# A change to a kernel

A Trainium2 kernel in raw Bass. Each change is traced through the code before it is run; then its result is given, and at the end why.

## The inputs

From the reference program:

~~~python
kernel_name = 'mk_recurrent_d1_jaxref_r4_85f685'
_drawn_inputs = setup_inputs
def setup_inputs(seed: int=0):
    np.random.seed(seed)
    _w = jnp.asarray
    def _L0_attn_setup():
        import jax, jax.numpy as jnp
        import numpy as np
        B, S, D, H = (2, 512, 512, 16)
        HD = D // H
        NEG = jnp.float32(-1000000000.0)
        key = jax.random.key(seed)
        ks = jax.random.split(key, 6)
        slopes = np.array([2 ** (-8.0 * (i + 1) / H) for i in range(H)], dtype=np.float32)
        return {'hidden_states': jax.random.normal(ks[0], (B, S, D), jnp.float32), 'qkv_w': jax.random.normal(ks[1], (3 * D, D), jnp.float32) * (1.0 / np.sqrt(D)), 'qkv_b': jax.random.normal(ks[2], (3 * D,), jnp.float32) * 0.01, 'out_w': jax.random.normal(ks[3], (D, D), jnp.float32) * (1.0 / np.sqrt(D)), 'out_b': jax.random.normal(ks[4], (D,), jnp.float32) * 0.01, 'alibi_slopes': jnp.asarray(slopes)}
    _L0_attn_in = _L0_attn_setup()
    def _L0_ffn_setup():
        import jax, jax.numpy as jnp
        import numpy as np
        B, S, H, E, K, I = (2, 256, 512, 32, 8, 192)
        key = jax.random.key(seed)
        ks = jax.random.split(key, 5)
        scaled = lambda k, shp, fan: jax.random.normal(k, shp, jnp.float32) * fan ** (-0.5)
        return {'hidden_states': jax.random.normal(ks[0], (B, S, H), jnp.float32), 'router_w': scaled(ks[1], (E, H), H), 'w_gate': scaled(ks[2], (E, H, I), H), 'w_up': scaled(ks[3], (E, H, I), H), 'w_down': scaled(ks[4], (E, I, H), I)}
    _L0_ffn_in = _L0_ffn_setup()
    _d = {'L0_attn_hidden_states': _L0_attn_in['hidden_states'], 'L0_attn_qkv_w': _L0_attn_in['qkv_w'], 'L0_attn_qkv_b': _L0_attn_in['qkv_b'], 'L0_attn_out_w': _L0_attn_in['out_w'], 'L0_attn_out_b': _L0_attn_in['out_b'], 'L0_attn_alibi_slopes': _L0_attn_in['alibi_slopes'], 'L0_ffn_router_w': _L0_ffn_in['router_w'], 'L0_ffn_w_gate': _L0_ffn_in['w_gate'], 'L0_ffn_w_up': _L0_ffn_in['w_up'], 'L0_ffn_w_down': _L0_ffn_in['w_down']}
    _x0 = _d['L0_attn_hidden_states']
    _d['L0_attn_hidden_states'] = jax.random.normal(jax.random.fold_in(jax.random.key(seed), 1), (2, 1024, 512), dtype=_x0.dtype)
    del _x0
    return _d
def setup_inputs(seed=0):
    import zlib
    import numpy as np
    out = dict(_drawn_inputs(seed))
    spreads = {}
    factors = {'L0_attn_qkv_b': 40.9, 'L0_attn_out_b': 44.5}
    for name, (base, spread) in spreads.items():
        noise = np.random.default_rng([zlib.crc32(name.encode()), seed]).standard_normal(out[name].shape)
        drawn = base * np.exp(spread * noise) if base else spread * noise
        out[name] = jnp.asarray(drawn.astype(out[name].dtype))
    for name, factor in factors.items():
        out[name] = (out[name] * factor).astype(out[name].dtype)
    return out
~~~

## The kernel

This version passes the check below. Parts that the changes do not touch are left out, as marked.

~~~python
from contextlib import ExitStack
import concourse.bass as bass
from concourse import mybir
ALU = mybir.AluOpType
ACT = mybir.ActivationFunctionType
AX_X = mybir.AxisListType.X
F32 = mybir.dt.float32
F16 = mybir.dt.float16
I32 = mybir.dt.int32
U32 = mybir.dt.uint32
SX = 16.0
SW = 64.0
UNSCALE = 1.0 / (SX * SW)
SROUTE = 4096.0
def attention_times_moe_kernel(nc, x, qkv_w, qkv_b, out_w, out_b, slopes, router_w, w_gate, w_up, w_down, out):
    B, S, D = x.shape
    H = slopes.shape[0]
    HD = D // H
    E, _, I = w_gate.shape
    P = 128
    T = B * S
    NT = T // P
    C = D // P
    QT = S // P
# ... lines 25 to 36 left out
    NW = C * 2 * 2 * I + 4 * D
    WSLOTS = 3
    WD = C * 2 * 2 * I
# ... lines 40 to 44 left out
    qk_dram = nc.dram_tensor("qk_parts", [2, 2 * D, T], F16, kind="Internal").ap()
# ... lines 46 to 51 left out
    with ExitStack() as ctx:
        def sb(name, shape, dt=F32):
            return ctx.enter_context(nc.sbuf_tensor(name, shape, dt))
        def sem(name):
            return ctx.enter_context(nc.semaphore(name))
        bank = ctx.enter_context(nc.psum_tensor("bank", [P, 8, 512], F32))
# ... lines 58 to 62 left out
        wbuf = xT_all[:, :, :, :, :].rearrange("p i c t q -> p (i c t q)")
        wraw = wbuf[:, 0:8192].bitcast(F32)
        wg_raw, wu_raw = (wraw[:, i * C * I:(i + 1) * C * I].rearrange("p (c i) -> p c i", c=C) for i in range(2))
        wda_raw, wdb_raw = (wraw[:, 2 * C * I + i * D:2 * C * I + (i + 1) * D] for i in range(2))
        w16 = wbuf[:, 8192:8192 + NW]
        w16_gu = w16[:, 0:WD].rearrange("p (c j q) -> p c j q", c=C, j=2)
        w16_d = w16[:, WD:NW].rearrange("p (a j d) -> p a j d", a=2, j=2)
        wslot = wbuf[:, 0:WSLOTS * NW].rearrange("p (s f) -> p s f", s=WSLOTS)
        v_sb = sb("v_sb", [P, NT, H, HD + 1])
        v_flat = v_sb[:, :, :, :].rearrange("p t h d -> p (t h d)")
        yg = [v_flat[:, s * K * D:(s + 1) * K * D].rearrange("p (k d) -> p k d", k=K) for s in range(2)]
        o_all = sb("o_all", [P, NT, D])
        o_T = o_all[:, :, :].rearrange("p t d -> p (t d)").rearrange("p (c k) -> p c k", c=C)
# ... lines 76 to 78 left out
        v_bias = sb("v_bias", [P, D])
        o_bias = sb("o_bias", [P, D])
        slope1 = sb("slope1", [P, H])
        slope = sb("slope", [P, H])
        rwst = sb("rwst", [E, D])
        scratch = sb("scratch", [P, SCRATCH])
# ... lines 85 to 89 left out
        mn = sb("mn", [P, QT])
        NR = H * T // P
        rden = sb("rden", [P, NR])
        ident16 = sb("ident16", [P, P], F16)
        identh = sb("identh", [P, P], F16)
        later = sb("later", [P, P], F16)
        q_off = sb("q_off", [P, QT, QT])
        k_bias4 = sb("k_bias4", [P, 4])
        k_bias = sb("k_bias", [P, H])
        rows_f = sb("rows_f", [P, QT, QT])
        rows16 = sb("rows16", [P, QT, QT, 3], F16)
# ... lines 101 to 108 left out
        def carve(at, shape, dt=F32):
# ... lines 110 to 121 left out
        for i in range(4):
            v, at = carve(at, [P, D]); wst.append(v)
        for i in range(2):
            v, at = carve(at, [P, D]); xn.append(v)
        for i in range(4):
            v, at = carve(at, [P, NTOK]); qk_f.append(v)
        for j in range(2):
            for i in range(4):
                v, at = carve(at, [P, NTOK], F16); qk_p[j].append(v)
# ... lines 131 to 133 left out
        for i in range(2):
            v, at = carve(at, [P, 2, D], F16); x16.append(v)
# ... lines 136 to 139 left out
        zero16, at = carve(at, [P, 512], F16)
        tri16, at = carve(at, [P, P], F16)
        ones16, at = carve(at, [P, P], F16)
        assert at <= SCRATCH, at
        xfree = o_all[:, :, :].rearrange("p t d -> p (t d)")
        at = 0
        def carve_x(at, shape, dt=F32):
# ... lines 147 to 149 left out
            words = n if dt != F16 else n // 2
# ... lines 151 to 156 left out
        mask16, at = carve_x(at, [P, NT, E], F16)
# ... lines 158 to 170 left out
        payload, at = carve_x(at, [P, NT * K, 3], F16)
        rhs, oh = [], []
        for i in range(2):
            v, at = carve_x(at, [P, 4, 3 * NB], F16); rhs.append(v)
            v, at = carve_x(at, [P, 4, P], F16); oh.append(v)
        assert at <= NT * D
        eq = v_flat[:, 0:NT * K * E].rearrange("p (t k e) -> p t k e", t=NT, k=K)
        cmp_e = v_flat[0:1, 0:NB * (E - 1)].rearrange("p (b e) -> p b e", b=NB)
        at = 0
        qs, ks, pr, alibi = [], [], [], []
# ... lines 181 to 186 stand in the diff
        for i in range(2):
            v, at = carve(at, [P, S]); alibi.append(v)
        rel, at = carve(at, [P, S])
        o_sb, v_cur = [], []
        for i in range(2):
            v, at = carve(at, [P, S]); o_sb.append(v)
        for i in range(2):
            v, at = carve(at, [P, QT, HD + 1]); v_cur.append(v)
        assert at <= SCRATCH, at
        at = 0
        xg, xb, ysb, h16, hT = [], [], [], [], []
        for i in range(4):
            v, at = carve(at, [P, 2 * D], F16); xg.append(v)
        for i in range(2):
            v, at = carve(at, [P, 2 * C, P], F16); xb.append(v)
            v, at = carve(at, [P, D]); ysb.append(v)
            v, at = carve(at, [P, 3, P], F16); h16.append(v)
            v, at = carve(at, [P, 3, P], F16); hT.append(v)
        tA, at = carve(at, [P, I])
        h_f, at = carve(at, [P, I])
        rb = []
        assert at <= SCRATCH - 2 * D, at
        at = SCRATCH - 2 * D
        for i in range(2):
            v, at = carve(at, [P, C, P]); rb.append(v)
# ... lines 212 to 214 left out
        for i in range(2):
            v, at = carve(at, [P, C, P], F16)
            w, at = carve(at, [P, C, P], F16); oT.append([v, w])
            v, at = carve(at, [P, C, P]); on.append(v)
            v, at = carve(at, [P, D]); ya.append(v)
            v, at = carve(at, [P, D]); xr.append(v)
            v, at = carve(at, [P, D]); th.append(v)
            v, at = carve(at, [P, D]); ga.append(v)
            v, at = carve(at, [P, D]); fin.append(v)
# ... lines 224 to 238 left out
        qk_hi = sem("qk_hi")
        qk_st = [sem(f"qk_st{i}") for i in range(4)]
        logits_ok = sem("logits_ok")
        ev_act = sem("ev_act")
        rch = sem("rch")
        consts_ok = sem("consts_ok")
        kb_ok = sem("kb_ok")
# ... lines 246 to 252 stand in the diff
        scores_seen = sem("scores_seen")
        slope_seen = sem("slope_seen")
        maxima_seen = sem("maxima_seen")
        s_free = sem("s_free")
        rows_ok = sem("rows_ok")
        rows_t = sem("rows_t")
        rows_in = sem("rows_in")
        st_full = sem("st_full")
# ... lines 261 to 269 left out
        wraw_ld = sem("wraw_ld")
        w16_hi = sem("w16_hi")
        w16_lo = sem("w16_lo")
        w_st = sem("w_st")
# ... lines 274 to 283 left out
        v_free = sem("v_free")
# ... lines 285 to 319 left out
        HEADS = B * H
        PAIR = [(hh, b) for hh in range(2) for b in range(B)]
        NL = len(PAIR)
        AUG = 3 * HD
        KR = AUG + 3 * QT
        @block.sync
        def _(sp):
# ... lines 327 to 332 left out
            sp.sem_inc(w_st, 16)
            for i in range(4):
                sp.dma_start(o_all[:, 4 * i:4 * i + 4, :], x_t[:, 4 * i:4 * i + 4, :]).then_inc(x_ld[i], 16)
            sp.dma_start(qk_bias[:, :], qkv_b[0:2 * D].rearrange("(r p) -> p r", p=P),
                         allow_slow_non_contiguous=True).then_inc(const_ld[0], 16)
            sp.dma_start(v_bias[:, :], qkv_b[2 * D:3 * D].partition_broadcast(P)).then_inc(const_ld[1], 16)
# ... lines 339 to 343 left out
            with sp.Fori(0, RQ // 4 - 1) as g:
# ... lines 345 to 351 left out
            with sp.Fori(0, NT // 2) as g:
# ... lines 353 to 357 left out
                sp.wait_ge(x16_st[s], NT // 2 * 16 + 16)
            with sp.Fori(0, 8) as r:
                for s in range(TG):
                    sp.wait_ge(qkf_free, r * 4 + (s + 5))
                    for j in range(2):
                        sp.dma_start(qk_dram[j, bass.ds(r * P, P), s * NTOK:(s + 1) * NTOK],
                                     qk_p[j][s]).then_inc(qk_st[s], 16)
# ... lines 365 to 378 stand in the diff
                sp.dma_start(o_dram[bass.ds(h * HD, HD), tok], o_sb[b][0:HD, :]).then_inc(o_st[b], 16)
                sp.dma_start(den_dram[bass.ds(h, 1), tok], o_sb[b][HD:HD + 1, :]).then_inc(o_st[b], 16)
            def load_weights(e):
                sp.dma_start(wg_raw, w_gate[bass.ds(e, 1), :, :].rearrange("e (c p) i -> p (e c) i", p=P))\
                    .then_inc(wraw_ld, 16)
                sp.dma_start(wu_raw, w_up[bass.ds(e, 1), :, :].rearrange("e (c p) i -> p (e c) i", p=P))\
                    .then_inc(wraw_ld, 16)
                sp.dma_start(wda_raw, w_down[bass.ds(e, 1), 0:IA, :].rearrange("e p d -> p (e d)"))\
                    .then_inc(wraw_ld, 16)
                for k in range(2):
                    sp.dma_start(wdb_raw[IB * k:IB * (k + 1), :],
                                 w_down[bass.ds(e, 1), IA:I, :].rearrange("e p d -> p (e d)"))\
                        .then_inc(wraw_ld, 16)
# ... lines 392 to 413 stand in the diff
            sp.dma_start(rden[:, :], den_dram.rearrange("h (a k) -> (h a) k", k=NR)).then_inc(den_ld, 16)
            sp.wait_ge(o_out, HEADS + 1)
            sp.wait_ge(w_st, E * 16 + 16)
            def load_slot(g, s):
                e = g * WSLOTS + s
                free_at = sp.value_load(slot_wait[0:1, bass.ds(e, 1)], min_val=1, max_val=NB + 2)
                sp.wait_ge(y_full, free_at)
# ... lines 421 to 425 left out
            with sp.Fori(0, E // WSLOTS) as g:
# ... lines 427 to 433 left out
            def load_rden(g):
                for s in range(2):
                    sp.wait_ge(on_ok, g * 2 + (s + 1))
                    for q in range(P // HD):
                        rows = rden_dram.rearrange("(c q) t -> q c t", c=C)[q:q + 1, :, bass.ds((g * 2 + s) * P, P)]\
                            .broadcast_to([HD, C, P])
                        sp.dma_start(rb[s][q * HD:(q + 1) * HD, :, :], rows).then_inc(rb_ld[s], 16)
            load_rden(0)
            sp.wait_ge(y_ok, NB + 2)
            def output_dma(g, tail):
# ... lines 444 to 446 left out
                if not tail:
# ... lines 448 to 451 left out
            with sp.Fori(0, NT // 2 - 1) as g:
# ... lines 453 to 457 left out
        def _(pe):
# ... lines 459 to 464 left out
            def turn(src, rows, n_bank):
                view = bank[:, n_bank, :].rearrange("p (c q) -> p c q", c=C)
                for c in range(C):
                    last = pe.transpose(view[:, c, 0:rows], src[0:rows, c * P:(c + 1) * P], ident[0:rows, 0:rows])
                return last.then_inc(tp_full, 1)
            with pe.Fori(0, RQ // 4) as g:
# ... lines 471 to 481 left out
            with pe.Fori(0, NT // 2) as g:
# ... lines 483 to 487 left out
            def three(o, aT, b, first=True, last=True, **kw):
                for k, (i, j) in enumerate(((0, 0), (0, 1), (1, 0))):
                    ins = pe.matmul(o, aT(i), b(j), start=first and k == 0, stop=last and k == 2, **kw)
                return ins
            for t in range(NT):
                for c in range(C):
                    ins = three(bank[:, 4, t * E:(t + 1) * E], lambda i: xT[i][:, c, t, :],
                                lambda j: rT[j][:, c, :], c == 0, c == C - 1)
            ins.then_inc(logits_ok, 1)
            def qk_tile(r, s):
                pe.wait_ge(proj_free, r * 4 + (s + 1))
                for c in range(C):
                    ins = three(bank[:, s, :],
                                lambda i: wT[i][:, c, bass.ds(r, 1), :].rearrange("p r q -> p (r q)"),
                                lambda j: xT[j][:, c, SUB * s:SUB * (s + 1), :].rearrange("p t q -> p (t q)"),
                                c == 0, c == C - 1)
# ... lines 504 to 518 left out
            with pe.Fori(0, 3) as r:
                for s in range(TG):
                    qk_tile(r + 1, s)
            with pe.Fori(0, 4) as r:
# ... lines 523 to 526 left out
            with pe.Fori(0, NT // 4) as g:
                for s in range(4):
                    pe.wait_ge(v_free, g * 4 + (s + 1))
                    for c in range(C):
                        ins = three(bank[:, s, :],
                                    lambda i: xT[i][:, c, bass.ds(g * 4 + s, 1), :].rearrange("p t q -> p (t q)"),
                                    lambda j: wT[j][:, c, 8:12, :].rearrange("p r q -> p (r q)"),
                                    c == 0, c == C - 1)
                    ins.then_inc(pq, 1)
# ... lines 536 to 553 stand in the diff
                t = bank[:, 0, :].bitcast(F16)
                for i in range(QT):
# ... lines 556 to 570 stand in the diff
                ins.then_inc(st_full, 1)
            def values(n, l, j):
                pe.wait_ge(p_ok, n * QT + (j + 3))
                if j == 0:
                    pe.wait_ge(v_ok, n + 1)
                    pe.wait_ge(o_out, n + 1)
                for half in range(2):
                    a, z = max(j * P, half * 512), (half + 1) * 512
                    if a < z:
                        ins = pe.matmul(bank[0:HD + 1, 6 + half, a - half * 512:512], v_cur[l % 2][:, j, :],
                                        pr[j % 2][:, a - j * P:z - j * P], start=(j == 0),
                                        stop=(j == 4 * half + 3))
                ins.then_inc(pv_done, 1)
            def four_heads(g, tail):
# ... lines 585 to 605 stand in the diff
            four_heads(H // 2 - 1, True)
            pe.wait_ge(o_out, HEADS + 1)
            def turn_block(g4, q):
                s = q % 2
                pe.wait_ge(xg_ld[q], g4 * 16 + 16)
                pe.wait_ge(xb_ok, g4 * 4 + (q + 1))
                t = bank[:, s, :].bitcast(F16).rearrange("p (c q) -> p c q", c=2 * C)
                for c in range(2 * C):
                    ins = pe.transpose(t[:, c, :], xg[q][:, c * P:(c + 1) * P], identh[:, :])
                ins.then_inc(tp2, 1)
            def gate_up(b, s, e):
# ... lines 617 to 619 left out
                for c in range(C):
                    ins = three(bank[:, 2 + s, 0:2 * I], lambda i: xb[s][:, i * C + c, :],
                                lambda j: wslot[:, bass.ds(e % WSLOTS, 1), (c * 2 + j) * 2 * I:(c * 2 + j + 1) * 2 * I]
                                .rearrange("p s q -> p (s q)"), c == 0, c == C - 1)
                ins.then_inc(gu_ok, 1)
            def turn_hidden(b, s):
                pe.wait_ge(h_lo, b + 1)
                pe.wait_ge(ht_ok, b + 1)
                t = bank[:, 6 + s, :].bitcast(F16).rearrange("p (c q) -> p c q", q=P)
# ... lines 629 to 631 left out
            def down(b, s, e):
                def wd(a, j, rows):
                    at_ = WD + (a * 2 + j) * D
                    return wslot[0:rows, bass.ds(e % WSLOTS, 1), at_:at_ + D].rearrange("p s d -> p (s d)")
# ... lines 636 to 643 left out
            def four_blocks(g, tail):
                e = [expert(g * 4 + q) for q in range(2)]
                for q in range(4):
# ... lines 647 to 649 left out
                    elif not tail:
                        turn_block(g + 1, q - 1)
                    if q < 2 or not tail:
                        e.append(expert(b + 2))
                        gate_up(b + 2, q % 2, e[q + 2])
                    if q < 3 or not tail:
# ... lines 656 to 663 left out
            with pe.Fori(0, NB // 4 - 1) as g:
# ... lines 665 to 667 left out
            with pe.Fori(0, NT // 2) as g:
                for s in range(2):
                    pe.wait_ge(ot_lo, g * 2 + (s + 3))
                    pe.wait_ge(fin_ok, g * 2 + 2)
                    for c in range(C):
                        ins = three(bank[:, 2 + s, :], lambda i: oT[s][i][:, c, :],
                                    lambda j: wT[j][:, c, 12:16, :].rearrange("p r q -> p (r q)"),
                                    c == 0, c == C - 1)
                    ins.then_inc(s_out, 1)
        @block.scalar
        def _(act):
            act.sem_inc(rows_in, 1)
# ... lines 680 to 682 left out
            act.activation(small[:, 0, :], small[:, 1, :], ACT.Sqrt, scale=1.0 / (SX * SX)).then_inc(std_ok, 1)
            def bank4(n):
                return bank[:, n, :].rearrange("p (c q) -> p c q", c=C)
            with act.Fori(0, (RQ + RO) // 4) as g:
                for s in range(4):
                    act.wait_ge(tp_full, g * 4 + (s + 1))
                    act.activation(wT[0][:, :, bass.ds(g * 4 + s, 1), :].rearrange("p c r q -> p c (r q)"),
                                   bank4(s % 2), ACT.Copy, scale=SW).then_inc(tp_hi, 1)
            act.wait_ge(tp_full, NI_R)
            act.activation(rT[0][:, :, :], bank4(0)[:, :, 0:E], ACT.Copy, scale=SW).then_inc(tp_hi, 1)
            with act.Fori(0, NT // 2) as g:
                for s in range(2):
                    act.wait_ge(tp_full, g * 2 + (NI_R + s + 1))
                    act.activation(xT[0][:, :, bass.ds(g * 2 + s, 1), :].rearrange("p c t q -> p c (t q)"),
                                   bank4((1 + s) % 2), ACT.Copy).then_inc(tp_hi, 1)
                    act.wait_ge(x16_st[s], g * 16 + 16)
                    act.activation(x16[s][:, 0, :], xn[s], ACT.Copy).then_inc(x_hi, 1)
            act.wait_ge(rstd_ok, 2)
            act.activation(rl, rr, ACT.Exp).then_inc(ev_act, 1)
            with act.Fori(0, 8) as r:
                for s in range(TG):
                    act.wait_ge(proj_full, r * 4 + (s + 1))
                    act.sem_inc(maxima_seen, 1)
                    act.wait_ge(qkf_free, r * 4 + (s + 1))
                    act.sem_inc(maxima_seen, 1)
                    act.activation(qk_f[s], bank[:, s, :], ACT.Identity, scale=qk_scale[:, bass.ds(r, 1)],
                                   bias=qk_bias[:, bass.ds(r, 1)]).then_inc(proj_free, 1)
                    act.wait_ge(proj_free, r * 4 + (s + 5))
                    act.wait_ge(qk_st[s], r * 32 + 16)
# ... lines 712 to 733 stand in the diff
                act.activation(pr[j % 2][:, 0:S - j * P],
                               bank[:, 2 + 2 * (j % 2):4 + 2 * (j % 2), :].rearrange("p a k -> p (a k)")[:, 0:S - j * P],
                               ACT.Exp, scale=1.0 / SS, bias=k_bias4[:, l:l + 1]).then_inc(p_ok, 1)
            def four_heads(g, tail):
                for l, (hh, b) in enumerate(PAIR):
                    n = g * NL + l
                    if b == 1 and not tail:
                        act.wait_ge(s_free, n * QT + (QT + 1))
                        act.sem_inc(maxima_seen, 1)
# ... lines 743 to 752 stand in the diff
            act.wait_ge(alibi_ok, 1)
            for hh in range(2):
                head_bias(hh, hh)
            act.wait_ge(v_free, NT + 4)
            lay_values(0, 0)
            rows_under_q(0, 0)
            with act.Fori(0, H // 2 - 1) as g:
                four_heads(g, False)
            four_heads(H // 2 - 1, True)
            def take_block(b, s):
                act.wait_ge(tp2, b + 3)
                act.wait_ge(gu_ok, b + 1)
                act.activation(xb[s].rearrange("p c q -> p (c q)"), bank[:, s, :].bitcast(F16), ACT.Copy).then_inc(xb_ok, 1)
            def tanh_gate(b, s):
                act.wait_ge(gu_ok, b + 3)
                act.wait_ge(hf_ok, b + 2)
                act.activation(tA, bank[:, 2 + s, 0:I], ACT.Tanh, scale=0.5 * UNSCALE).then_inc(tanh_ok, 1)
            def hidden_hi(b, s):
                act.wait_ge(hf_ok, b + 3)
                act.wait_ge(t2, b + 1)
                act.activation(h16[s][:, 0, :], h_f[:, 0:IA], ACT.Copy)
                act.activation(h16[s][:, 2, 0:IB], h_f[:, IA:I], ACT.Copy).then_inc(h_hi, 1)
# ... lines 775 to 788 left out
            with act.Fori(0, NB // 2 - 2) as g:
# ... lines 790 to 793 left out
            with act.Fori(0, NT // 2) as g:
                for s in range(2):
                    act.wait_ge(on_ok, g * 2 + (s + 3))
                    act.wait_ge(s_out, g * 2 + 2)
                    act.activation(oT[s][0], on[s], ACT.Copy, scale=SX).then_inc(ot_hi, 1)
                for s in range(2):
                    act.wait_ge(fin_ok, g * 2 + 2)
                    act.wait_ge(ya_ok, g * 2 + (s + 3))
                    act.activation(th[s], ya[s], ACT.Tanh, scale=0.5).then_inc(th_ok, 1)
        @block.vector
        def _(dve):
            dve.sem_inc(tp_lo, 2)
            dve.sem_inc(proj_free, 4)
            dve.sem_inc(s_free, 1)
            dve.sem_inc(o_out, 1)
            dve.sem_inc(v_free, 4)
# ... lines 810 to 816 left out
            def bank4(n):
                return bank[:, n, :].rearrange("p (c q) -> p c q", c=C)
# ... lines 819 to 834 left out
            dve.tensor_scalar(slope[:, :], slope[:, :], SS, None, ALU.mult).then_inc(rstd_ok, 1)
            dve.wait_ge(kb_ok, 1)
            dve.wait_ge(rstd_ok, 1)
            dve.tensor_tensor(k_bias[:, :], k_bias[:, :], slope1[:, :], ALU.mult).then_inc(kb_ok, 1)
            dve.memset(qk_scale[:, 0:4], UNSCALE * SX * HD ** -0.5)
            dve.memset(qk_scale[:, 4:8], UNSCALE * SX)
            dve.wait_ge(const_ld[0], 16)
            dve.tensor_scalar(qk_bias[:, 0:4], qk_bias[:, 0:4], SX * HD ** -0.5, None, ALU.mult)
            dve.tensor_scalar(qk_bias[:, 4:8], qk_bias[:, 4:8], SX, None, ALU.mult).then_inc(dch, 1)
            dve.wait_ge(dch, 4)
            with dve.Fori(0, (RQ + RO) // 4) as g:
                for s in range(4):
                    hi, lo = (wT[i][:, :, bass.ds(g * 4 + s, 1), :].rearrange("p c r q -> p c (r q)") for i in range(2))
                    dve.wait_ge(tp_hi, g * 4 + (s + 1))
                    dve.scalar_tensor_tensor(out=lo, in0=bank4(s % 2), scalar=SW, in1=hi,
                                             op0=ALU.mult, op1=ALU.subtract).then_inc(tp_lo, 1)
            dve.wait_ge(tp_hi, NI_R)
            dve.scalar_tensor_tensor(out=rT[1][:, :, :], in0=bank4(0)[:, :, 0:E], scalar=SW, in1=rT[0][:, :, :],
                                     op0=ALU.mult, op1=ALU.subtract).then_inc(tp_lo, 1)
            def normalise(t, s):
                dve.wait_ge(tp_full, t + (NI_R - 1))
                dve.wait_ge(x_lo_ok, t + 1)
                dve.tensor_scalar(xn[s], o_all[:, bass.ds(t, 1), :].rearrange("p t d -> p (t d)"),
                                  mvs[:, bass.ds(t, 1), 0:1].rearrange("p t d -> p (t d)"), rstd[:, bass.ds(t, 1)],
                                  ALU.subtract, ALU.mult).then_inc(xn_ok, 1)
            def x_lo(t, s):
                hi, lo = (xT[i][:, :, bass.ds(t, 1), :].rearrange("p c t q -> p c (t q)") for i in range(2))
                dve.wait_ge(tp_hi, t + (NI_R + 1))
                dve.scalar_tensor_tensor(out=lo, in0=bank4((1 + s) % 2), scalar=1.0, in1=hi,
                                         op0=ALU.mult, op1=ALU.subtract).then_inc(tp_lo, 1)
            normalise(0, 0)
            with dve.Fori(0, NT // 2 - 1) as g:
# ... lines 867 to 874 left out
            dve.tensor_scalar(rl, lg, UNSCALE, None, ALU.mult).then_inc(rt, 1)
# ... lines 876 to 894 left out
            dve.tensor_tensor(rr, rl, mask16, ALU.mult).then_inc(rt, 1)
            dve.wait_ge(rt, 8)
            dve.tensor_tensor(route[:, :, :], rr, small[:, 2, :].unsqueeze(2).broadcast_to([P, NT, E]), ALU.mult)\
# ... lines 898 to 913 left out
            dve.tensor_tensor(below, below, nblk.unsqueeze(1).broadcast_to([P, E, E]), ALU.mult).then_inc(rt, 1)
# ... lines 915 to 919 left out
            dve.tensor_scalar(base, first, float(P), 1.0, ALU.mult, ALU.add).then_inc(rt, 1)
# ... lines 921 to 923 left out
            dve.tensor_tensor(val, val, mask16, ALU.mult).then_inc(rt, 1)
# ... lines 925 to 932 left out
            dve.tensor_tensor(eq, eq, route[:, :, :].unsqueeze(2).broadcast_to([P, NT, K, E]), ALU.mult)\
# ... lines 934 to 945 left out
            dve.tensor_scalar(pay[:, :, :, 1], w8, SROUTE, None, ALU.mult).then_inc(rt, 1)
            dve.wait_ge(rt, R + 19)
            dve.scalar_tensor_tensor(out=pay[:, :, :, 2], in0=w8, scalar=SROUTE, in1=pay[:, :, :, 1],
                                     op0=ALU.mult, op1=ALU.subtract).then_inc(rt, 1)
# ... lines 950 to 953 left out
            dve.tensor_scalar(slot_wait[0:1, 0:WSLOTS], first[0:1, 0:WSLOTS], 0.0, 1.0, ALU.mult, ALU.add)
# ... lines 955 to 960 left out
            def list_step(i, s):
# ... lines 962 to 965 left out
                for q in range(4):
                    ins = dve.scalar_tensor_tensor(
# ... lines 968 to 970 left out
                        .broadcast_to([P, 3, NB]), op0=ALU.is_equal, op1=ALU.mult)
                ins.then_inc(rhs_ok, 1)
            with dve.Fori(0, NT // 2) as g:
# ... lines 974 to 976 left out
            with dve.Fori(0, NT // 4) as g:
                for s in range(4):
                    list_step(g * 4 + (NT + s), s % 2)
                    dve.wait_ge(pq, g * 4 + (s + 1))
                    dve.scalar_tensor_tensor(
                        out=v_sb[:, bass.ds(g * 4 + s, 1), :, 0:HD].rearrange("p t h d -> p (t h) d"),
                        in0=bank[:, s, :].rearrange("p (h d) -> p h d", h=H), scalar=UNSCALE,
                        in1=v_bias[:, :].rearrange("p (h d) -> p h d", h=H),
                        op0=ALU.mult, op1=ALU.add).then_inc(v_free, 1)
            dve.wait_ge(cnt_ok, 2)
            dve.tensor_copy(tok_idx[:, :], bank[:, 7, 0:NB])
            dve.tensor_scalar(slot_wl[:, :], bank[:, 7, 2 * NB:3 * NB], UNSCALE / SROUTE, None, ALU.mult)\
                .then_inc(rt, 1)
            dve.wait_ge(rt, R + 25)
            dve.scalar_tensor_tensor(out=slot_w[:, :], in0=bank[:, 7, NB:2 * NB], scalar=UNSCALE / SROUTE,
                                     in1=slot_wl[:, :], op0=ALU.mult, op1=ALU.add).then_inc(rstd_ok, 1)
            def row_max(n, k, hh):
                i = QT - 1 - k
                keys = (i + 1) * P
                if k == 0:
# ... lines 997 to 1003 stand in the diff
                dve.wait_ge(s_free, n * QT + (QT + 1))
                dve.wait_ge(rows_t, n + 1)
                dve.tensor_scalar(k_bias4[:, l:l + 1], k_bias[:, bass.ds(h, 1)], 1.0, None, ALU.mult)
                dve.scalar_tensor_tensor(out=rows_f[:, :, :], in0=q_off[:, :, :], scalar=slope1[:, bass.ds(h, 1)],
                                         in1=mn[:, :].unsqueeze(2).broadcast_to([P, QT, QT]),
                                         op0=ALU.mult, op1=ALU.add).then_inc(rch, 1)
                dve.wait_ge(rch, n * 4 + 1)
                dve.tensor_copy(rows16[:, :, :, 0], rows_f[:, :, :]).then_inc(rch, 1)
                dve.wait_ge(rch, n * 4 + 2)
                dve.tensor_tensor(rows_f[:, :, :], rows_f[:, :, :], rows16[:, :, :, 0], ALU.subtract).then_inc(rch, 1)
                dve.wait_ge(rch, n * 4 + 3)
                dve.tensor_copy(rows16[:, :, :, 1], rows_f[:, :, :]).then_inc(rch, 1)
                dve.wait_ge(rch, n * 4 + 4)
# ... lines 1017 to 1030 stand in the diff
                dve.wait_ge(o_st[b], h * 32 + 32)
                dve.tensor_copy(o_sb[b][0:HD + 1, :], bank[0:HD + 1, 6:8, :].rearrange("p a k -> p (a k)"))\
                    .then_inc(o_out, 1)
            def four_heads(g, tail):
                for l, (hh, b) in enumerate(PAIR):
                    n = g * NL + l
                    if not (tail and l == NL - 1):
                        nh = g * 2 + (hh + b)
                        for k in range(QT):
                            row_max((n + 1, nh), k, PAIR[(l + 1) % NL][0])
                        make_rows(n + 1, nh, (l + 1) % NL)
                    split_lo(n)
                    take_output(n, g * 2 + hh, b)
            dve.wait_ge(kb_ok, 2)
            for k in range(QT):
                row_max((0, 0), k, 0)
            make_rows(0, 0, 0)
            with dve.Fori(0, H // 2 - 1) as g:
                four_heads(g, False)
            four_heads(H // 2 - 1, True)
            def hidden(b, s):
                dve.wait_ge(tanh_ok, b + 1)
                dve.scalar_tensor_tensor(out=tA, in0=tA, scalar=1.0, in1=bank[:, 2 + s, 0:I],
                                         op0=ALU.add, op1=ALU.mult).then_inc(a_ok, 1)
                dve.wait_ge(a_ok, b + 1)
                dve.scalar_tensor_tensor(out=h_f, in0=bank[:, 2 + s, I:2 * I], scalar=0.5 * UNSCALE * UNSCALE * SX,
                                         in1=tA, op0=ALU.mult, op1=ALU.mult).then_inc(hf_ok, 1)
            def hidden_lo(b, s):
                dve.wait_ge(h_hi, b + 1)
                dve.tensor_tensor(h16[s][:, 1, :], h_f[:, 0:IA], h16[s][:, 0, :], ALU.subtract)
                dve.tensor_tensor(h16[s][:, 2, IB:P], h_f[:, IA:I], h16[s][:, 2, 0:IB], ALU.subtract).then_inc(h_lo, 1)
            def take_hidden(b, s):
                dve.wait_ge(t2, b + 3)
                dve.wait_ge(y_full, b + 1)
                dve.tensor_copy(hT[s].rearrange("p m q -> p (m q)"), bank[:, 6 + s, :].bitcast(F16)[:, 0:3 * P])\
                    .then_inc(ht_ok, 1)
            def weigh(g2, s, first_pair):
# ... lines 1068 to 1070 left out
                dve.tensor_scalar(ysb[s], bank[:, 4 + s, :], slot_w[:, bass.ds(g2 * 2 + s, 1)], None, ALU.mult)\
                    .then_inc(y_ok, 1)
            def block_pair(g, tail=False, first_pair=False):
                for s in range(2):
                    if not tail:
                        hidden(g * 2 + (s + 2), s)
                    if not (tail and s == 1):
                        take_hidden(g * 2 + (s + 1), 1 - s)
                    if not tail:
# ... lines 1080 to 1089 left out
            with dve.Fori(0, NB // 2 - 2) as g:
                block_pair(g + 1)
            block_pair(NB // 2 - 1, tail=True)
# ... lines 1093 to 1098 left out
            with dve.Fori(0, NT // 2) as g:
                for s in range(2):
                    dve.wait_ge(rb_ld[s], g * 64 + 64)
                    dve.tensor_tensor(on[s], o_T[:, :, bass.ds((g * 2 + s) * P, P)], rb[s], ALU.mult)\
                        .then_inc(on_ok, 1)
                for s in range(2):
                    dve.wait_ge(ot_hi, g * 2 + (s + 1))
                    dve.scalar_tensor_tensor(out=oT[s][1], in0=on[s], scalar=SX, in1=oT[s][0],
                                             op0=ALU.mult, op1=ALU.subtract).then_inc(ot_lo, 1)
                for s in range(2):
# ... lines 1109 to 1112 left out
                    dve.scalar_tensor_tensor(out=ga[s], in0=th[s], scalar=1.0, in1=ya[s], op0=ALU.add, op1=ALU.mult)\
                        .then_inc(dch, 1)
                    dve.wait_ge(s_out, g * 2 + (s + 3))
                    dve.scalar_tensor_tensor(out=fin[s], in0=bank[:, 2 + s, :], scalar=UNSCALE, in1=o_bias[:, :],
                                             op0=ALU.mult, op1=ALU.add).then_inc(dch, 1)
                    dve.wait_ge(dch, g * 6 + (DB + 3 * s + 2))
                    dve.scalar_tensor_tensor(out=ga[s], in0=ga[s], scalar=0.5, in1=fin[s], op0=ALU.mult,
                                             op1=ALU.mult).then_inc(dch, 1)
# ... lines 1121 to 1124 left out
        def _(pool):
# ... lines 1126 to 1134 left out
            pool.iota(q_off[:, :, :], pattern=[[-P, QT], [P, QT]], base=0, channel_multiplier=-1,
                      allow_small_or_imprecise_dtypes=True)
            pool.iota(k_bias[:, :], pattern=[[0, H]], base=0, channel_multiplier=1,
# ... lines 1138 to 1149 left out
            pool.memset(tri16, 1.0).then_inc(kch, 1)
# ... lines 1151 to 1153 left out
            pool.wait_ge(kch, 1)
# ... lines 1155 to 1158 left out
            with pool.Fori(0, NT // 2) as g:
                for s in range(2):
                    pool.wait_ge(x_hi, g * 2 + (s + 1))
                    pool.tensor_tensor(x16[s][:, 1, :], xn[s], x16[s][:, 0, :], ALU.subtract).then_inc(x_lo_ok, 1)
            def qk_lo(r, s):
                pool.wait_ge(qk_hi, r * 4 + (s + 1))
                pool.tensor_tensor(qk_p[1][s], qk_f[s], qk_p[0][s], ALU.subtract).then_inc(qkf_free, 1)
            with pool.Fori(0, 8) as r:
                for s in range(TG):
                    qk_lo(r, s)
# ... lines 1169 to 1178 stand in the diff
                pool.wait_ge(kch, 3 * b + 2)
                pool.affine_select(out=v, in_=v, compare_op=ALU.is_ge, fill=0.0, base=0,
                                   pattern=[[-3, QT], [0, P]], channel_multiplier=1).then_inc(kch, 1)
# ... lines 1182 to 1188 stand in the diff
            pool.wait_ge(alibi_ok, 1)
            pool.wait_ge(const_ld[3], 16)
            no_key = pool.to_reg(-1.0e9 * SS)
            with pool.Fori(0, H // 2) as g:
                for hh in range(2):
                    pool.wait_ge(slope_rel, g * 2 + (hh + 1))
                    pool.sem_inc(slope_seen, 1)
                    pool.affine_select(out=alibi[hh], in_=alibi[hh], compare_op=ALU.is_ge, fill=no_key,
                                       base=S - P, pattern=[[-1, S]], channel_multiplier=1).then_inc(alibi_ok, 1)
# ... lines 1198 to 1223 left out
            with pool.Fori(0, NB // 4 - 2) as g:
# ... lines 1225 to 1240 left out
            with pool.Fori(0, NT // 2) as g:
# ... lines 1242 to 1246 left out
def kernel(**inputs):
# ... lines 1248 to 1253 left out
    for name in _INS:
        a = _np.ascontiguousarray(inputs[name])
        arrays[f"in_{name}_dram"] = a
        args.append(nc.dram_tensor(f"in_{name}_dram", a.shape, _mybir.dt.from_np(a.dtype), kind="ExternalInput").ap())
    for i, (shape, dtype) in enumerate(_OUTS):
        dt = _mybir.dt.from_np(_np.dtype(dtype))
        args.append(nc.dram_tensor(f"out_{i}_dram", shape, dt, kind="ExternalOutput").ap())
# ... lines 1261 to 1264 left out
~~~

## The check

Each version is built for the chip and then run in the instruction-level simulator with its race detector on. The run must end, and the outputs must be finite and agree with the reference within bounds. A version can fail by a data race, a semaphore race, a deadlock, NaN or inf, wrong values, a read of memory that it has not written, or a refusal by the build. The simulator fills memory that was never written with NaN and refuses most reads of bytes that still belong to an earlier tile. The race detector takes semaphore waits and drains, with what follows from them, as order. Queue order serves between TensorE's matmuls and transposes, except in the row-tile case below; on another engine it does not order a compute instruction's write after an earlier compute instruction's read, whatever the distance. It also counts as data races, when nothing orders them, two engines on one PSUM bank and 32-partition quadrant, reads included; two matmuls from different row tiles of one tiling mode into one bank and quadrant; and two Pool instructions in which different Q7 cores both read or both write the same 16 partitions, the cores being counted from each operand's start partition. A wait on an engine's compute instruction covers its earlier compute instructions. Most reads of SBUF or PSUM bytes last written under another tensor's name are refused, padding included.

## Change 1, to the kernel above

~~~diff
--- before.py
+++ after.py
@@ -181,6 +181,10 @@
         for i in range(2):
             v, at = carve(at, [P, S], F16); qs.append(v)
             v, at = carve(at, [P, S], F16); ks.append(v)
+        for i in range(2):
+            qs.append(wbuf[:, (5 + i) * S:(6 + i) * S])
+            ks.append(wbuf[:, 8192 + (5 + i) * S:8192 + (6 + i) * S])
+        assert S >= 2 * (2 * C * I + 2 * D) // 5 and 5 * S >= NW
         tb, at = carve(at, [P, S])
         for i in range(2):
             v, at = carve(at, [P, S]); pr.append(v)
@@ -246,7 +250,7 @@
         dch = sem("dch")
         pch = sem("pch")
         kch = sem("kch")
-        qk_in = [sem(f"qk_in{i}") for i in range(2)]
+        qk_in = [sem(f"qk_in{i}") for i in range(4)]
         slope_rel = sem("slope_rel")
         alibi_ok = sem("alibi_ok")
         s_full = sem("s_full")
@@ -365,14 +369,15 @@
             for s in range(TG):
                 sp.wait_ge(qk_st[s], 8 * 2 * 16 + 16)
             sp.wait_ge(alibi_ok, 1)
-            def load_head(row, b):
+            def load_head(g, l):
+                row, b = (g * 2 + PAIR[l][0]) * HD, PAIR[l][1]
                 tok = slice(b * S, (b + 1) * S)
                 for k, j in enumerate((0, 0, 1)):
-                    sp.dma_start(qs[b][HD * k:HD * (k + 1), :],
-                                 qk_dram[j, bass.ds(row, HD), tok]).then_inc(qk_in[b], 16)
+                    sp.dma_start(qs[l][HD * k:HD * (k + 1), :],
+                                 qk_dram[j, bass.ds(row, HD), tok]).then_inc(qk_in[l], 16)
                 for k, j in enumerate((0, 1, 0)):
-                    sp.dma_start(ks[b][HD * k:HD * (k + 1), :],
-                                 qk_dram[j, bass.ds(row + D, HD), tok]).then_inc(qk_in[b], 16)
+                    sp.dma_start(ks[l][HD * k:HD * (k + 1), :],
+                                 qk_dram[j, bass.ds(row + D, HD), tok]).then_inc(qk_in[l], 16)
             def store_head(h, b):
                 tok = slice(b * S, (b + 1) * S)
                 sp.wait_ge(o_out, h * 2 + (b + 2))
@@ -392,22 +397,24 @@
             def store_weights(e):
                 sp.wait_ge(w16_lo, e + 1)
                 sp.dma_start(w_tab[bass.ds(e, 1), :, :].rearrange("e p f -> p (e f)"), w16).then_inc(w_st, 16)
-            for b in range(B):
-                load_head(0, b)
+            def four_heads(g, tail):
+                for l, (hh, b) in enumerate(PAIR):
+                    if not tail:
+                        sp.wait_ge(st_full, g * (NL * QT) + (l + 1) * QT)
+                        load_head(g + 1, l)
+                    store_weights(g * NL + l)
+                    if not (tail and l == NL - 1):
+                        load_weights(g * NL + (l + 1))
+                    store_head(g * 2 + hh, b)
+            load_head(0, 0)
+            load_head(0, 1)
             sp.wait_ge(v_free, NT + 4)
+            load_head(0, 2)
+            load_head(0, 3)
             load_weights(0)
-            with sp.Fori(0, H - 1) as h:
-                for b in range(B):
-                    sp.wait_ge(st_full, h * (B * QT) + (b + 1) * QT)
-                    load_head(h * HD + HD, b)
-                    store_weights(h * 2 + b)
-                    load_weights(h * 2 + (b + 1))
-                    store_head(h, b)
-            for b in range(B):
-                store_weights(E - 2 + b)
-                if b == 0:
-                    load_weights(E - 1)
-                store_head(H - 1, b)
+            with sp.Fori(0, H // 2 - 1) as g:
+                four_heads(g, False)
+            four_heads(H // 2 - 1, True)
             for b in range(B):
                 sp.wait_ge(o_st[b], 32 * H + 32)
             sp.dma_start(o_T, o_dram.rearrange("(c p) t -> p c t", p=P)).then_inc(ot_ld, 16)
@@ -536,18 +543,18 @@
                     list_step(g * 4 + (NT + s), s % 2)
             pe.matmul(bank[:, 7, :], zero16[:, 0:P], zero16, start=False, stop=True).then_inc(cnt_ok, 1)
             pe.wait_ge(v_free, NT + 4)
-            def scores(n, b, k):
+            def scores(n, g, l, k):
                 i = QT - 1 - k
                 if k == 0:
-                    pe.wait_ge(qk_in[b], n[1] * 96 + 96)
-                pe.wait_ge(s_free, n[0] * QT + (k + 1))
+                    pe.wait_ge(qk_in[l], g * 96 + 96)
+                pe.wait_ge(s_free, n * QT + (k if k > QT // 2 else k + 1))
                 if k == 0:
-                    pe.wait_ge(rows_in, n[0] + 1)
+                    pe.wait_ge(rows_in, n + 1)
                 keys = (i + 1) * P
                 for a in range(0, keys, 512):
                     w = min(512, keys - a)
-                    ins = pe.matmul(bank[:, a // 512, 0:w], qs[b][0:AUG, i * P:(i + 1) * P],
-                                    ks[b][0:AUG, a:a + w], start=True, stop=True)
+                    ins = pe.matmul(bank[:, a // 512 if k < QT // 2 else k % 2, 0:w], qs[l][0:AUG, i * P:(i + 1) * P],
+                                    ks[l][0:AUG, a:a + w], start=True, stop=True)
                 ins.then_inc(s_full, 1)
             def shift_rows(n):
                 pe.wait_ge(rows_ok, n + 1)
@@ -556,15 +563,15 @@
                     ins = pe.transpose(t[0:3 * QT, i * P:(i + 1) * P],
                                        rows16[:, i, :, :].rearrange("p j r -> p (j r)"), identh[:, :])
                 ins.then_inc(rows_t, 1)
-            def scores_t(n, b, j):
+            def scores_t(n, l, j):
                 if j == 0:
                     pe.wait_ge(rows_in, n + 2)
                 pe.wait_ge(p_ok, n * QT + (j + 1))
                 queries = S - j * P
                 for a in range(0, queries, 512):
                     w = min(512, queries - a)
-                    ins = pe.matmul(bank[:, 2 + 2 * (j % 2) + a // 512, 0:w], ks[b][0:KR, j * P:(j + 1) * P],
-                                    qs[b][0:KR, j * P + a:j * P + a + w], start=True, stop=a > 0)
+                    ins = pe.matmul(bank[:, 2 + 2 * (j % 2) + a // 512, 0:w], ks[l][0:KR, j * P:(j + 1) * P],
+                                    qs[l][0:KR, j * P + a:j * P + a + w], start=True, stop=a > 0)
                     if a == 0:
                         ins = pe.matmul(bank[:, 2 + 2 * (j % 2), 0:P], ident16[:, :], later[:, :],
                                         start=False, stop=True)
@@ -585,21 +592,21 @@
                 for l, (hh, b) in enumerate(PAIR):
                     n = g * NL + l
                     more = not (tail and l == NL - 1)
-                    nb = PAIR[(l + 1) % NL][1]
-                    nh = g * 2 + (hh + b)
+                    g1, l1 = g + (l + 1) // NL, (l + 1) % NL
                     for j in range(QT):
                         if more and j < QT // 2:
-                            for k in (2 * j, 2 * j + 1):
-                                scores((n + 1, nh), nb, k)
+                            scores(n + 1, g1, l1, 2 * j)
                         if more and j == 6:
                             shift_rows(n + 1)
-                        scores_t(n, b, j)
+                        scores_t(n, l, j)
+                        if more and j < QT // 2:
+                            scores(n + 1, g1, l1, 2 * j + 1)
                         if j:
                             values(n, l, j - 1)
                     values(n, l, QT - 1)
             pe.wait_ge(consts_ok, 1)
             for k in range(QT):
-                scores((0, 0), 0, k)
+                scores(0, 0, 0, k)
             shift_rows(0)
             with pe.Fori(0, H // 2 - 1) as g:
                 four_heads(g, False)
@@ -712,22 +719,22 @@
                     act.activation(qk_p[0][s], qk_f[s], ACT.Copy).then_inc(qk_hi, 1)
             def head_bias(h, hh):
                 act.activation(alibi[hh], rel, ACT.Copy, scale=slope[:, bass.ds(h, 1)]).then_inc(slope_rel, 1)
-            def rows_under_q(n, b):
+            def rows_under_q(n, l):
                 act.wait_ge(rows_t, n + 2)
-                act.activation(qs[b][AUG:KR, :], bank[0:3 * QT, 0, :].bitcast(F16), ACT.Copy).then_inc(rows_in, 1)
+                act.activation(qs[l][AUG:KR, :], bank[0:3 * QT, 0, :].bitcast(F16), ACT.Copy).then_inc(rows_in, 1)
             def lay_values(h, l):
                 b = PAIR[l][1]
                 act.activation(v_cur[l % 2], v_sb[:, b * QT:(b + 1) * QT, bass.ds(h, 1), :]
                                .rearrange("p j h d -> p j (h d)"), ACT.Copy).then_inc(v_ok, 1)
-            def split_hi(e):
-                act.wait_ge(wraw_ld, e * 80 + 80)
-                act.sem_inc(maxima_seen, 1)
-                act.wait_ge(w_st, e * 16 + 16)
-                act.sem_inc(maxima_seen, 1)
-                act.activation(w16_gu[:, :, 0, 0:I], wg_raw, ACT.Copy, scale=SW)
-                act.activation(w16_gu[:, :, 0, I:2 * I], wu_raw, ACT.Copy, scale=SW)
-                act.activation(w16_d[:, 0, 0, :], wda_raw, ACT.Copy, scale=SW)
-                act.activation(w16_d[:, 1, 0, :], wdb_raw, ACT.Copy, scale=SW).then_inc(w16_hi, 1)
+            def split_hi(e, k):
+                if k == 0:
+                    act.wait_ge(wraw_ld, e * 80 + 80)
+                    act.sem_inc(maxima_seen, 1)
+                    act.wait_ge(w_st, e * 16 + 16)
+                    act.sem_inc(maxima_seen, 1)
+                to, raw = ((w16_gu[:, :, 0, 0:I], wg_raw), (w16_gu[:, :, 0, I:2 * I], wu_raw),
+                           (w16_d[:, 0, 0, :], wda_raw), (w16_d[:, 1, 0, :], wdb_raw))[k]
+                act.activation(to, raw, ACT.Copy, scale=SW).then_inc(w16_hi, 1)
             def softmax(n, l, j):
                 act.wait_ge(st_full, n * QT + (j + 1))
                 act.wait_ge(pv_done, n * QT + (j + 1))
@@ -743,10 +750,10 @@
                         head_bias(g * 2 + (hh + 2), hh)
                     for j in range(QT):
                         if j == 6 and not (tail and l == NL - 1):
-                            rows_under_q(n + 1, PAIR[(l + 1) % NL][1])
+                            rows_under_q(n + 1, (l + 1) % NL)
                         softmax(n, l, j)
-                        if j == 4:
-                            split_hi(n)
+                        if 3 <= j < 7:
+                            split_hi(n, j - 3)
                         if j == 3 and not (tail and l == NL - 1):
                             lay_values(g * 2 + (hh + b), (l + 1) % NL)
             act.wait_ge(kb_ok, 2)
@@ -997,7 +1004,9 @@
                     dve.wait_ge(alibi_ok, n[1] + 2)
                 dve.wait_ge(s_full, n[0] * QT + (k + 1))
                 dve.sem_inc(scores_seen, 1)
-                dve.tensor_tensor_reduce(tb[:, 0:keys], bank[:, 0:2, :].rearrange("p a k -> p (a k)")[:, 0:keys],
+                s_ = bank[:, 0:2, :].rearrange("p a k -> p (a k)") if k < QT // 2 else bank[:, k % 2, :]
+                at_ = 0 if k < QT // 2 else k % 2 * 512
+                dve.tensor_tensor_reduce(tb[:, at_:at_ + keys], s_[:, 0:keys],
                                          alibi[hh][:, S - keys:S], -1.0 / SS, 3.0e38, ALU.add, ALU.min,
                                          mn[:, i:i + 1]).then_inc(s_free, 1)
             def make_rows(n, h, l):
@@ -1017,14 +1026,13 @@
                 dve.tensor_tensor(rows16[:, :, :, 2], rows_f[:, :, :], rows16[:, :, :, 1], ALU.subtract)\
                     .then_inc(rows_ok, 1)
             def split_lo(e):
-                dve.wait_ge(w16_hi, e + 1)
                 hi, lo = w16_gu[:, :, 0, :], w16_gu[:, :, 1, :]
-                for a, raw in ((0, wg_raw), (I, wu_raw)):
-                    dve.scalar_tensor_tensor(out=lo[:, :, a:a + I], in0=raw, scalar=SW, in1=hi[:, :, a:a + I],
-                                             op0=ALU.mult, op1=ALU.subtract)
-                for a, raw in ((0, wda_raw), (1, wdb_raw)):
-                    ins = dve.scalar_tensor_tensor(out=w16_d[:, a, 1, :], in0=raw, scalar=SW, in1=w16_d[:, a, 0, :],
-                                                   op0=ALU.mult, op1=ALU.subtract)
+                for k, (to, h, raw) in enumerate(((lo[:, :, 0:I], hi[:, :, 0:I], wg_raw),
+                                                  (lo[:, :, I:2 * I], hi[:, :, I:2 * I], wu_raw),
+                                                  (w16_d[:, 0, 1, :], w16_d[:, 0, 0, :], wda_raw),
+                                                  (w16_d[:, 1, 1, :], w16_d[:, 1, 0, :], wdb_raw))):
+                    dve.wait_ge(w16_hi, e * 4 + (k + 1))
+                    ins = dve.scalar_tensor_tensor(out=to, in0=raw, scalar=SW, in1=h, op0=ALU.mult, op1=ALU.subtract)
                 ins.then_inc(w16_lo, 1)
             def take_output(n, h, b):
                 dve.wait_ge(pv_done, n * QT + (QT + 2))
@@ -1169,10 +1177,11 @@
             pool.wait_ge(go_list, 1)
             pool.memset(v_sb[:, :, :, HD:HD + 1], 1.0).then_inc(pch, 1)
             pool.wait_ge(pch, 5)
+            pool.wait_ge(v_free, NT + 4)
             pool.wait_ge(rstd_ok, 3)
             for s in range(TG):
                 pool.wait_ge(qk_st[s], 8 * 2 * 16 + 16)
-            for b in range(B):
+            for b in range(NL):
                 r = ks[b][AUG:KR, :]
                 v = r.rearrange("p (j k) -> p j k", j=QT)
                 pool.memset(r, SS).then_inc(kch, 1)
@@ -1182,7 +1191,7 @@
                 pool.wait_ge(kch, 3 * b + 3)
                 pool.affine_select(out=v, in_=v, compare_op=ALU.is_ge, fill=0.0, base=2,
                                    pattern=[[3, QT], [0, P]], channel_multiplier=-1).then_inc(kch, 1)
-            pool.wait_ge(kch, 3 * B + 1)
+            pool.wait_ge(kch, 3 * NL + 1)
             pool.sem_inc(consts_ok, 1)
             pool.iota(rel, pattern=[[1, S]], base=P - S, channel_multiplier=-1,
                       allow_small_or_imprecise_dtypes=True).then_inc(alibi_ok, 1)
~~~

### Trace

1. Hunks in order.
- Carve: qs[2], qs[3], ks[2], ks[3] become slices of wbuf (xT_all), with one assert.
- Semaphores: qk_in grows from 2 to 4.
- sync: load_head(g, l) fills slot l. four_heads replaces the per-head loop, and load_head(0, 2) and load_head(0, 3) stand after the v_free wait.
- PE scores: waits on qk_in[l]; s_free is relaxed for k > 4; k >= 4 goes to bank k % 2. scores_t takes l. The odd score tile moves behind scores_t.
- ACT: rows_under_q takes l; split_hi becomes four pieces at j = 3..6, w16_hi +4 per expert.
- DVE: row_max reads bank k % 2 for k >= 4 and writes tb at 0 or 512; split_lo waits per piece.
- Pool: extra v_free wait, four constant blocks, kch 13.

2. Sizes: S=1024, D=512, H=16, HD=32, C=4, I=192, E=32, QT=8, NL=4, NT=16. NW = 3072 + 2048 = 5120. wbuf has 2*4*16*128 = 16384 f16 elements. Raw weights take 2*(2*4*192 + 2*512) = 5120 elements, 0..5120. w16 is 8192..13312. qs[2] = 5120..6144, qs[3] = 6144..7168, ks[2] = 13312..14336, ks[3] = 14336..15360. No overlap. Assert: 1024 >= 5120 // 5 = 1024, and 5120 >= 5120; both hold. All stay in xT_all, so no change of tensor name occurs.

3. Can the new slots be overwritten while xT is still read? The value projection is the last printed PE reader. DVE starts v_free at 4 and adds 16, so 20 = NT + 4 means every projection was evacuated. sync has `sp.wait_ge(v_free, NT + 4)` ahead of load_head(0, 2); Pool has the same wait ahead of the memsets. Does the Pool wait block something needed for v_free? The next line waits rstd_ok 3, whose third increment DVE posts after its v loop, so the added wait asks for nothing later. Closed.

4. Pool constants: kch is 1 after tri16. For b=0 memset gives 2, wait 2, then 3, wait 3, then 4. For b=3 the waits are 11 and 12, ending at 13 = 3*4+1. Rows 96..119 of each ks are written; the DMAs write 0..95. Every operand starts at partition 96, so the same cores own the same partitions. consts_ok follows, and PE waits it.

5. load_head counts. Each call is 6 DMAs, 96. PE for head n = 4g+l waits qk_in[l] >= 96g+96. Head 0: 96 on slot 0; head 2: 96 on slot 2, loaded initially; head 4: g1 = 0+1, l1 = 0, wait 192. The reload follows `sp.wait_ge(st_full, g * (NL * QT) + (l + 1) * QT)`: for g=0, l=0 that is 8, scores_t(0, 0, 7) done, the last reader of slot 0. For g=6, l=3 it is 192+32 = 224, head 27. The next batch on that semaphore starts only after PE met the previous total, so no partial counts mix. Last load is g+1 = 7, heads 28..31; the tail loads none.

6. The row is (g*2+PAIR[l][0])*32: l=2, g=1 gives 96, head 3 = n//2 for n=6. Correct. Weights: e runs 0..27 in the loop and 28..31 in the tail; load of 31 comes at tail l=2, and l=3 skips it. store_head(g*2+hh, b) has the former order.

7. Score banks. s_free starts at 1, so value 8n+m means row_max up to k = m-2 is complete. k=4 waits 8n+5: k=3 done, banks 0 and 1 free. k=5 (bank 1) waits 8n+5: its last reader was k=3, done. k=6 (bank 0) waits 8n+6: k=4 done. k=7 (bank 1) waits 8n+7: k=5 done. Head n+1, k=0 waits 8(n+1)+1: all eight done. Keys at k=4 are 512, one bank. While PE writes k=5 in bank 1, DVE reads only `bank[:, 0, :]`. Does DVE read the right place? `s_` uses k % 2 as PE does. No collision.

8. tb. s_full for k=5 no longer implies row_max 4 complete; would the two writes of tb race? k=4 writes 0..512, k=5 512..896, k=6 0..256, k=7 512..640. k=5 against k=3 (0..640): the matmul of k=5 waited for k=3. k=6 against k=4 and k=7 against k=5 are ordered the same way. mn columns differ, and make_rows waits s_free 8n+9 before reading. Closed by `at_`.

9. Bank 0 for the rows: shift_rows waits rows_ok, after all maxima. rows_under_q(n+1) reads bank 0; the next bank 0 write, scores(n+2, k=0), waits rows_in n+3, which is that copy. It writes qs[l1][96:120], the slot scores_t(n+1, l1) reads after rows_in n+3. Earlier readers of those rows, head n-3, finished before rows_t n+3.

10. split_hi: w16_hi reaches 4e+4 per expert. DVE waits 4e+1..4e+4 with pieces in the same order: gate, up, w_down a, w_down b. For e=0: 1, 2, 3, 4; e=31: 125..128. Piece k=0 holds the wraw_ld and w_st waits; later pieces follow them on ACT. DVE's lo write against the DMA of expert e-1: w16_hi 4e+1 exists only after w_st 16e+16. Reload of raw follows w16_lo e+1, behind all four DVE reads and, through w16_hi 4e+4, all ACT reads.

11. Deadlock question: ACT now blocks at j=3 of head n for load_weights(n). sync issues it after st_full 8n and split_lo(n-1). split_lo(n-1) needs ACT's j=6 of head n-1 and make_rows(n), both before head n. PE's scores(n+1, 1) needs row_max(n+1, 0), behind take_output(n-1), whose pv_done PE has posted. scores_t(n, j) waits softmax j-2 only. rows_under_q(n+1) at j=6 needs shift_rows(n+1), which PE issues before scores_t(n, 6); PE there needs only softmax 4. No cycle.

12. End: slot loads rewrite 0..15360 after `sp.wait_ge(o_out, HEADS + 1)` = 33, which follows the last values and so all score reads. Two more semaphores are small against the 256 on the core, of which some are reserved. Lines 58 to 62 and 76 to 78 are left out; nothing printed puts another user in 13312..15360.

13. Weighing: the riskiest access is the k=5..7 matmul under the relaxed s_free wait, closed by the parity of banks together with `at_` in tb. The slots in xT_all close on the v_free and st_full waits. No fault was found, and the forecast is a pass.

Verdict before the run: it passes the check (chance of passing: 87 in 100).

### Result

The version passed the check.

## Why change 1 passed

A near version failed with a data race:

~~~text
RaceCondition: Single-core race (core 0)
WRITE(scratch) without proper synchronization with prior op WRITE(scratch) which is DVE instruction #376, but this WRITE is only synchronized with DVE instructions through #375.
Prior Instruction I-5294 : DVE TENSOR_TENSOR_REDUCE_ADD_MIN out=[dt.float32@scratch_set+2048:[[12320, 128], [1, 512]], dt.float32@mn_set+3:[[8, 128], [1, 1]]] in=[dt.float32@bank_set:[[4096, 128], [1, 512]], dt.float32@scratch_set+5632:[[12320, 128], [1, 512]], 300000000000000000000000000000000000000, -0.00390625] isa_opcode=174 verify=True op_name=TENSOR_TENSOR_REDUCE_ADD_MIN rd1_en=True subdim=0 shape=CustomDveShape.TTSS imm2=0.0 row=1 perf_max=0 stateful=False 
[cut]
~~~

From that version to this one:

~~~diff
--- before.py
+++ after.py
@@ -1006,5 +1006,6 @@
                 dve.sem_inc(scores_seen, 1)
                 s_ = bank[:, 0:2, :].rearrange("p a k -> p (a k)") if k < QT // 2 else bank[:, k % 2, :]
-                dve.tensor_tensor_reduce(tb[:, 0:keys], s_[:, 0:keys],
+                at_ = 0 if k < QT // 2 else k % 2 * 512
+                dve.tensor_tensor_reduce(tb[:, at_:at_ + keys], s_[:, 0:keys],
                                          alibi[hh][:, S - keys:S], -1.0 / SS, 3.0e38, ALU.add, ALU.min,
                                          mn[:, i:i + 1]).then_inc(s_free, 1)
~~~

The easiest place to break is `tb` under the relaxed wait `s_free, n * QT + (k if k > QT // 2 else k + 1)`. Both k=4 and k=5 wait for 8n+5, which covers row_max only through k=3. So `s_full` for k=5 gives no order after the k=4 reduction. In the former kernel `k + 1` supplied that order.

`at_` separates the outputs: k=4 writes `tb` 0..512, k=5 512..896, k=6 0..256, k=7 512..640. Same-half pairs are ordered, since k=6 waits for k=4 and k=7 for k=5; k=5 overlaps k=3 (0..640), which is covered. Reads use banks 0 and 1 alternately.

The near version wrote `tb[:, 0:keys]` every time. Its message names the prior write: `scratch_set+2048`, where `tb` starts, 512 long, with `mn_set+3`, hence i=3, k=4. The later write is cut off. It is likely k=5, over 0..384, synchronised only through #375, likely k=3.

The deciding rule comes from the message and the check's description: two overlapping VectorE writes need an order backed by a wait or an explicit drain, and queue order did not serve. Nothing printed reads `tb` after these writes, so damage on a chip from the near version is unclear and not run.

The trace in hindsight. Step 8 decided it: it asked whether the two `tb` writes race and closed that with the 0 and 512 halves; step 7 gave the wait values. Both recount correctly.

Step 11 has two false statements. "scores_t(n, j) waits softmax j-2 only": at j=0 it also waits `rows_in, n + 2`. "PE there needs only softmax 4": `shift_rows(n + 1)` also waits `rows_ok, n + 2`, from DVE's make_rows(n+1). Neither closes a cycle. That step also leaves out take_output's `o_st` wait, and its j-2 rests on an unprinted initial `p_ok`.

Step 12 rested on left-out lines for 13312..15360, and step 3 takes the third `rstd_ok` increment partly from unprinted ones. The pass settles those doubts for the simulator.

To carry over. When a wait that throttles a producer is relaxed so that two bank halves can alternate, check every other buffer the consumers write, throwaway outputs included: on VectorE the checker wants overlapping writes ordered by a wait or an explicit drain, or kept disjoint.
